# A change to a kernel

A Trainium2 kernel in raw Bass. Each change is traced through the code before it is run; then its result is given, and at the end why.

## The reference

~~~python
import numpy as np
import jax
import jax.numpy as jnp
def _softmax(x, axis=-1):
    return jax.nn.softmax(x, axis=axis)
def _gelu(x):
    return jax.nn.gelu(x, approximate=True)
def _silu(x):
    return jax.nn.silu(x)
def _sigmoid(x):
    return jax.nn.sigmoid(x)
def _layernorm(x, axis=-1, eps=1e-05):
    m = jnp.mean(x, axis=axis, keepdims=True)
    v = jnp.var(x, axis=axis, keepdims=True)
    return (x - m) / jnp.sqrt(v + eps)
def _scatter_add(tgt, idx, src, axis=0):
    return tgt.at[idx].add(src)
def _segment_sum(src, seg, n):
    return jax.ops.segment_sum(src, seg, n)
kernel_name = 'mk_adj_resnorm_d1_adj_r2_5c7c2e'
def setup_inputs(seed: int=0):
    np.random.seed(seed)
    _w = jnp.asarray
    def _rec_inputs():
        import jax
        import jax.numpy as jnp
        _gk = jax.random.key(seed)
        x = 7.22e-05 + 1 * jax.random.normal(jax.random.fold_in(_gk, 1), (1354, 512), jnp.float32)
        _a = jax.random.bernoulli(jax.random.fold_in(_gk, 2), 0.0014771, (1354, 1354))
        _a = jnp.logical_or(_a, jnp.swapaxes(_a, -1, -2))
        _a = jnp.logical_or(_a, jnp.eye(1354, dtype=bool))
        _af = _a.astype(jnp.float32)
        _d = jnp.maximum(_af.sum(-1), 1.0) ** (-0.5)
        _af = _af * _d[..., :, None] * _d[..., None, :]
        adj = _af
        return (x, adj)
    x, adj = _rec_inputs()
    def _L0_gnn_setup():
        import jax, jax.numpy as jnp
        import numpy as np
        N = 4096
        D = 512
        def adjacent_mat(adj):
            adj = adj + jnp.eye(adj.shape[0], dtype=adj.dtype)
            deg = jnp.sum(adj, axis=1)
            dinv = jnp.where(deg > 0, deg ** (-0.5), 0.0).astype(adj.dtype)
            return dinv[:, None] * adj * dinv[None, :]
        key = jax.random.key(seed)
        k1, k2 = jax.random.split(key)
        x = jax.random.normal(k1, (N, D), dtype=jnp.float32)
        Coefficient2 = 1e-08 * jnp.ones((N, N), dtype=jnp.float32)
        A = jax.random.uniform(k2, (N, N), dtype=jnp.float32)
        return {'x': x, 'Coefficient2': Coefficient2, 'A': A}
    _L0_gnn_all = _L0_gnn_setup()
    _L0_gnn_in = {k: v for k, v in _L0_gnn_all.items() if k in ()}
    del _L0_gnn_all
    return {'x': x, 'adj': adj}
def reference(x, adj):
    import jax
    import jax.numpy as jnp
    def _L0_gnn_ref(x, Coefficient2, A):
        import jax, jax.numpy as jnp
        import numpy as np
        N = 4096
        D = 512
        def adjacent_mat(adj):
            adj = adj + jnp.eye(adj.shape[0], dtype=adj.dtype)
            deg = jnp.sum(adj, axis=1)
            dinv = jnp.where(deg > 0, deg ** (-0.5), 0.0).astype(adj.dtype)
            return dinv[:, None] * adj * dinv[None, :]
        A_c = jax.lax.stop_gradient(A)
        adj = adjacent_mat((A_c + A_c.T) * 0.5)
        y = Coefficient2 @ adj
        y = y @ x
        return y
    x = _layernorm(x + _L0_gnn_ref(x, adj, adj), axis=-1)
    return x
_drawn_inputs = setup_inputs
def setup_inputs(seed=0):
    import zlib
    import numpy as np
    out = dict(_drawn_inputs(seed))
    spreads = {}
    factors = {}
    for name, (base, spread) in spreads.items():
        noise = np.random.default_rng([zlib.crc32(name.encode()), seed]).standard_normal(out[name].shape)
        drawn = base * np.exp(spread * noise) if base else spread * noise
        out[name] = jnp.asarray(drawn.astype(out[name].dtype))
    for name, factor in factors.items():
        out[name] = (out[name] * factor).astype(out[name].dtype)
    return out
~~~

## The kernel

This version passes the check below.

~~~python
import concourse.bass as bass
from concourse import mybir
from contextlib import ExitStack
def gcn_residual_layernorm_kernel(nc: bass.Bass, x: bass.AP, adj: bass.AP, adjt: bass.AP, out: bass.AP):
    fp32 = mybir.dt.float32
    f32r = mybir.dt.float32r
    ALU = mybir.AluOpType
    ACT = mybir.ActivationFunctionType
    P = 128
    N, D = x.shape
    NT = (N + P - 1) // P
    FULL = NT - 1
    T = FULL
    TAIL = N - FULL * P
    G1 = 8
    SW = G1 * P
    RW = N - SW
    EPS = 1e-5
    BIG = 1e38
    NRING = 8
    NOWN = 2
    NX = 5
    NSLOT = 3
    HW2 = 768
    TW = 1376
    SPLIT = 64
    KH = FULL // 2
    DUP1 = 48
    DUP2 = TAIL - DUP1
    WARM, WARM2 = 12, 10
    LOADS = [0, 1, 2, 3, 4, 5, 6, 7, T, 8, 9]
    PASS1 = [0, 1, 2, 3, 4, 5, 6, 7, 8, T, 9]
    PASS2 = [T, 0, 1, 2, 3, 4, 5, 6, 7, 8, 9]
    FULLS = list(range(FULL))
    LAST_ACC = [10, 8, 9]
    U_ORDER = [*range(G1), *LAST_ACC]
    AT_BANK = (3, 4, 5, 6)
    LAST_BANK = (7, 0)
    def rows(t):
        return TAIL if t == T else P
    def loaded(k):
        return LOADS.index(k)
    def bank2(m):
        return m - G1
    def u_slot(m):
        return (0, 1, T)[m - G1]
    def chunks(d):
        return ((0, 512), (512, SW), (SW, N)) if d == 0 else ((0, SW), (SW, N))
    def s_count(d):
        return sum(len(chunks(j)) for j in range(d + 1))
    def hi_pieces(k):
        return ((0, 256), (256, SW)) if k < 3 else ((0, SW),)
    def lo_pieces(k):
        return ((0, 256), (256, SW)) if k == 0 else ((0, SW),)
    def count(pieces, k, c0):
        return sum(len(pieces(j)) for j in FULLS[:k]) + [c[0] for c in pieces(k)].index(c0) + 1
    def all_of(pieces, k):
        return count(pieces, k, pieces(k)[-1][0])
    ctx = ExitStack()
    with ctx:
        def sb(name, shape, dt=fp32):
            return ctx.enter_context(nc.sbuf_tensor(name, shape, dt))
        def sem(name):
            return ctx.enter_context(nc.semaphore(name))
        w_hi = sb("w_hi", [P, NSLOT * SW], f32r)
        w_lo = sb("w_lo", [P, NSLOT * SW], f32r)
        v_hi = sb("v_hi", [P, NT, D], f32r)
        v_lo = sb("v_lo", [P, NT, D], f32r)
        v_x = sb("v_x", [P, D], f32r)
        t_hi = sb("t_hi", [P, TW], f32r)
        t_lo = sb("t_lo", [P, TW], f32r)
        with nc.sbuf_tensor("ring_early", [P, NRING - NOWN, N], fp32) as ring_early:
            pass
        u_hi = sb("u_hi", [P, G1, D], f32r)
        u_lo = sb("u_lo", [P, G1, D], f32r)
        xs = sb("xs", [P, NX, D])
        ring_own = sb("ring_own", [P, NOWN, N])
        AT = sb("AT", [P, NT, N])
        S2 = sb("S2", [P, FULL, RW])
        ident2 = sb("ident2", [P, P])
        sums = sb("sums", [P, NT, 3])
        sum01 = sb("sum01", [P, 1])
        deg = sb("deg", [P, NT])
        positive = sb("positive", [P, NT])
        power = sb("power", [P, NT])
        dinv = sb("dinv", [P, NT])
        mhalf = sb("mhalf", [P, 1])
        stats = sb("stats", [P, 2, 6])
        mv = sb("mv", [P, 2, 2])
        veps = sb("veps", [P, 2])
        rstd = sb("rstd", [P, 2])
        bank = [ctx.enter_context(nc.psum_tensor(f"bank{b}", [P, 512], fp32)) for b in range(8)]
        a_here = [sem(f"a_here{d}") for d in range(NT)]
        at_here = [sem(f"at_here{d}") for d in range(NT)]
        ca_here = [sem(f"ca_here{c}") for c in range(3)]
        ct_here = [sem(f"ct_here{c}") for c in range(3)]
        x_here = [sem(f"x_here{e}") for e in range(NX)]
        res_here = [sem(f"res_here{e}") for e in range(NX)]
        fills = sem("fills")
        zeroed = sem("zeroed")
        consts = sem("consts")
        diag_done = sem("diag_done")
        s_done = sem("s_done")
        sum_done = sem("sum_done")
        deg_done = sem("deg_done")
        mask_done = sem("mask_done")
        pow_done = sem("pow_done")
        dinv_done = sem("dinv_done")
        x_hi_done = sem("x_hi_done")
        x_lo_done = sem("x_lo_done")
        w_hi_done = sem("w_hi_done")
        w_lo_done = sem("w_lo_done")
        t_hi_done = sem("t_hi_done")
        t_lo_done = sem("t_lo_done")
        x_packed = sem("x_packed")
        t_packed = sem("t_packed")
        at_packed = sem("at_packed")
        u_packed = sem("u_packed")
        p1_done = sem("p1_done")
        p1_acc = sem("p1_acc")
        p2_done = sem("p2_done")
        p2_acc = sem("p2_acc")
        u_hi_done = sem("u_hi_done")
        u_lo_done = sem("u_lo_done")
        w2_hi_done = sem("w2_hi_done")
        w2_lo_done = sem("w2_lo_done")
        h_hi_done = sem("h_hi_done")
        h_lo_done = sem("h_lo_done")
        h_done = sem("h_done")
        last_done = sem("last_done")
        res_done = sem("res_done")
        stats_done = sem("stats_done")
        mean_done = sem("mean_done")
        veps_done = sem("veps_done")
        rstd_done = sem("rstd_done")
        ln_done = sem("ln_done")
        out_done = [sem(f"out_done{e}") for e in range(NX)]
        out_end = sem("out_end")
        block = ctx.enter_context(nc.Block())
        def words(ap):
            return ap.bitcast(fp32)
        def x_uses(e):
            return len(range(e, NT, NX))
        def x_landed(d):
            return 16 * (d // NX + 1) + (16 if LOADS[d] == T else 0)
        def res_landed(i):
            return 16 * (i // NX + 1) + (16 if i == T else 0)
        def ring_strip(d, p, c0, c1):
            r = d % NRING
            return ring_own[:p, r, c0:c1] if r < NOWN else ring_early[:p, r - NOWN, c0:c1]
        def u_part(hi, m):
            if m < G1:
                return (u_hi if hi else u_lo)[:, m, :]
            return (v_hi if hi else v_lo)[:, u_slot(m), :]
        def slot1(w, k, c0, c1):
            at = (k % NSLOT) * SW
            return w[:, at + c0:at + c1]
        def slot2(w, k):
            at = (NSLOT - 1) * SW + (k % 3) * RW
            return w[:, at:at + RW]
        def slot3(w, i, h, m):
            at = ((2 * i + h) % 4) * HW2
            return w[:, at:at + KH * m]
        @block.sync
        def _(sp):
            def load_x(d):
                k, e = LOADS[d], d % NX
                if d >= NX:
                    sp.wait_ge(x_hi_done, d - NX + 1)
                    sp.wait_ge(x_lo_done, d - NX + 1)
                load_rows(xs[:, e, :], x, k, x_here[e])
            def load_rows(dst, src, k, done):
                if k < FULL:
                    sp.dma_start(dst[0:P, :], src[k * P:(k + 1) * P, :]).then_inc(done, 16)
                else:
                    sp.dma_start(dst[0:SPLIT, :], src[k * P:k * P + SPLIT, :]).then_inc(done, 16)
                    sp.dma_start(dst[SPLIT:TAIL, :], src[k * P + SPLIT:N, :]).then_inc(done, 16)
            for c, (c0, c1) in enumerate(chunks(0)):
                sp.dma_start(ring_strip(0, P, c0, c1), adj[0:P, c0:c1]).then_inc(ca_here[c], 16)
            load_x(0)
            for d in range(1, NT):
                k = LOADS[d]
                if d >= NRING:
                    j = LOADS[d - NRING]
                    if j == T:
                        sp.wait_ge(t_hi_done, 1)
                        sp.wait_ge(t_lo_done, 1)
                    else:
                        sp.wait_ge(w_hi_done, all_of(hi_pieces, j))
                        sp.wait_ge(w_lo_done, all_of(lo_pieces, j))
                load_rows(ring_strip(d, P, 0, N), adj, k, a_here[d])
                load_rows(AT[:, k, :], adjt, k, at_here[d])
                load_x(d)
            def pack_high(hi, done):
                sp.dma_start(words(v_x[0:64, :]), words(hi[0:64, :])).then_inc(done, 16)
                sp.dma_start(words(v_x[64:TAIL, :]), words(hi[64:TAIL, :])).then_inc(done, 16)
            def pack_low(hi, lo, done):
                sp.dma_start(words(hi[TAIL:TAIL + DUP1, :]), words(lo[0:DUP1, :])).then_inc(done, 16)
                sp.dma_start(words(v_x[TAIL:TAIL + DUP2, :]), words(lo[DUP1:TAIL, :])).then_inc(done, 16)
            def pack_t(n, done):
                sp.wait_ge(t_hi_done, n)
                sp.wait_ge(t_lo_done, n)
                sp.dma_start(words(t_hi[TAIL:TAIL + DUP1, :N]), words(t_hi[0:DUP1, :N])).then_inc(done, 16)
                sp.dma_start(words(t_lo[TAIL:TAIL + DUP2, :N]), words(t_hi[DUP1:TAIL, :N])).then_inc(done, 16)
            def load_residual(i):
                load_rows(xs[:, i % NX, :], x, i, res_here[i % NX])
            sp.wait_ge(x_hi_done, loaded(T) + 1)
            sp.wait_ge(x_lo_done, loaded(T) + 1)
            pack_high(v_hi[:, T, :], x_packed)
            pack_low(v_hi[:, T, :], v_lo[:, T, :], x_packed)
            pack_t(1, t_packed)
            sp.wait_ge(x_hi_done, NT)
            sp.wait_ge(x_lo_done, NT)
            for i in range(NX):
                load_residual(i)
            pack_t(2, at_packed)
            sp.wait_ge(u_hi_done, G1 + 1)
            pack_high(v_hi[:, u_slot(T), :], u_packed)
            sp.wait_ge(u_lo_done, G1 + 1)
            pack_low(v_hi[:, u_slot(T), :], v_lo[:, u_slot(T), :], u_packed)
            for i in range(NT):
                p, e = rows(i), i % NX
                sp.wait_ge(ln_done, i + 1)
                p = min(p, SPLIT) if i == T else p
                sp.dma_start(out[i * P:i * P + p, :], xs[:p, e, :]).then_inc(out_done[e], 16)
                if i + NX < NT:
                    sp.wait_ge(out_done[e], 16 * (i // NX + 1))
                    load_residual(i + NX)
            for e in range(NX):
                sp.wait_ge(out_done[e], 16 * x_uses(e))
            sp.wait_ge(out_end, 16)
        @block.gpsimd
        def _(pool):
            nc.gpsimd.memset(ident2[:], 0.0).then_inc(fills, 1)
            nc.gpsimd.memset(mhalf[:], -0.5).then_inc(fills, 1)
            pool.wait_ge(fills, 2)
            nc.gpsimd.affine_select(out=ident2[:], in_=ident2[:], compare_op=ALU.not_equal, fill=2.0, base=0,
                                    pattern=[[-1, P]], channel_multiplier=1).then_inc(consts, 1)
            pool.wait_ge(consts, 1)
            for d in range(NT):
                k = LOADS[d]
                p, c = rows(k), k * P
                if d == 0:
                    pool.wait_ge(ca_here[0], 16)
                else:
                    pool.wait_ge(a_here[d], 16 if k < FULL else 32)
                nc.gpsimd.tensor_tensor(ring_strip(d, p, c, c + p), ring_strip(d, p, c, c + p), ident2[:p, :p],
                                        ALU.add).then_inc(diag_done, 1)
                pool.wait_ge(deg_done, d + 1)
                nc.gpsimd.tensor_tensor(power[:p, k:k + 1], deg[:p, k:k + 1], mhalf[:p, :],
                                        ALU.pow).then_inc(pow_done, 1)
            for i in range(NT):
                p, e = rows(i), i % 2
                pool.wait_ge(veps_done, i + 1)
                nc.gpsimd.tensor_tensor(rstd[:p, e:e + 1], veps[:p, e:e + 1], mhalf[:p, :],
                                        ALU.pow).then_inc(rstd_done, 1)
        def wait_slot1(eng, k):
            if k >= NSLOT:
                eng.wait_ge(p1_done, PASS1.index(k - NSLOT) + 1)
        def wait_slot2(eng, k):
            if k < 3:
                eng.wait_ge(p1_done, PASS1.index(FULL - 2) + 1)
            else:
                eng.wait_ge(p2_done, PASS2.index(k - 3) + 1)
        def wait_slot3(eng, i, h):
            if i == 0:
                eng.wait_ge(p1_acc, G1)
            elif i == 1:
                eng.wait_ge(p2_acc, 3)
            else:
                eng.wait_ge(h_done, 2 * i + h - 3)
        def at_source(i, h, m):
            return AT[:, h * KH:(h + 1) * KH, i * P:i * P + m]
        def at_part(w, i, h, m):
            return slot3(w, i, h, m).rearrange("p (k c) -> p k c", c=m)
        def wait_u(eng, m):
            if m < G1:
                eng.wait_ge(p1_acc, m + 1)
            else:
                eng.wait_ge(p2_acc, LAST_ACC.index(m) + 1)
        def u_bank(m):
            return bank[m] if m < G1 else bank[bank2(m)]
        @block.scalar
        def _(act):
            for c, (c0, c1) in enumerate(chunks(0)):
                act.dma_start(AT[:, 0, c0:c1], adjt[0:P, c0:c1]).then_inc(ct_here[c], 16)
            def x_high(d):
                k, e = LOADS[d], d % NX
                p = rows(k)
                act.wait_ge(x_here[e], x_landed(d))
                nc.scalar.activation(v_hi[:p, k, :], xs[:p, e, :], ACT.Copy, scale=0.5).then_inc(x_hi_done, 1)
            def w_high(d):
                k = LOADS[d]
                act.wait_ge(dinv_done, d + 1)
                if k == T:
                    nc.scalar.activation(t_hi[:TAIL, :N], ring_strip(d, TAIL, 0, N), ACT.Copy,
                                         scale=dinv[:TAIL, k:k + 1]).then_inc(t_hi_done, 1)
                    return
                wait_slot1(act, k)
                for c0, c1 in hi_pieces(k):
                    nc.scalar.activation(slot1(w_hi, k, c0, c1), ring_strip(d, P, c0, c1), ACT.Copy,
                                         scale=dinv[:, k:k + 1]).then_inc(w_hi_done, 1)
            def w2_high(k):
                wait_slot2(act, k)
                nc.scalar.activation(slot2(w_hi, k), S2[:, k, :], ACT.Copy,
                                     scale=dinv[:, k:k + 1]).then_inc(w2_hi_done, 1)
            def u_high(m):
                p = rows(m)
                wait_u(act, m)
                nc.scalar.activation(u_part(True, m)[:p, :], u_bank(m)[:p, :], ACT.Copy,
                                     scale=dinv[:p, m:m + 1]).then_inc(u_hi_done, 1)
            def at_high(i, h):
                m = rows(i)
                wait_slot3(act, i, h)
                nc.scalar.activation(at_part(w_hi, i, h, m), at_source(i, h, m), ACT.Copy).then_inc(h_hi_done, 1)
            for d in range(NT):
                x_high(d)
                w_high(d)
            act.wait_ge(dinv_done, NT)
            for k in range(3):
                w2_high(k)
            for m in range(G1):
                u_high(m)
            w2_high(3)
            w2_high(4)
            act.wait_ge(p2_done, 1)
            nc.scalar.activation(t_hi[:TAIL, :N], AT[:TAIL, T, :], ACT.Copy).then_inc(t_hi_done, 1)
            w2_high(5)
            at_high(0, 0)
            w2_high(6)
            at_high(0, 1)
            for k in range(7, FULL):
                w2_high(k)
            for m in LAST_ACC:
                u_high(m)
            for i in range(1, NT):
                for h in range(2):
                    at_high(i, h)
            act.wait_ge(ln_done, NT)
            act.dma_start(out[T * P + SPLIT:N, :], xs[SPLIT:TAIL, T % NX, :]).then_inc(out_end, 16)
        @block.vector
        def _(dve):
            for tile in (t_hi, t_lo, v_hi[:, T, :], v_x):
                nc.vector.memset(words(tile[96:P, :]), 0.0).then_inc(zeroed, 1)
            def form_s(d):
                k = LOADS[d]
                p = rows(k)
                dve.wait_ge(diag_done, d + 1)
                for c, (c0, c1) in enumerate(chunks(d)):
                    if d == 0:
                        dve.wait_ge(ca_here[c], 16)
                        dve.wait_ge(ct_here[c], 16)
                    else:
                        dve.wait_ge(a_here[d], 16 if k < FULL else 32)
                        dve.wait_ge(at_here[d], 16 if k < FULL else 32)
                    dst = S2[:, k, :] if c0 == SW and k < FULL else ring_strip(d, p, c0, c1)
                    nc.vector.scalar_tensor_tensor(dst, ring_strip(d, p, c0, c1), 1.0, AT[:p, k, c0:c1],
                                                   ALU.mult, ALU.add,
                                                   accum_out=sums[:p, k, c:c + 1]).then_inc(s_done, 1)
                    if d == 0 and c == 1:
                        dve.wait_ge(s_done, 2)
                        nc.vector.tensor_scalar(sum01[:, :], sums[:, 0, 0:1], sums[:, 0, 1:2], None,
                                                ALU.add).then_inc(sum_done, 1)
            def degree(d):
                k = LOADS[d]
                p = rows(k)
                dve.wait_ge(s_done, s_count(d))
                if d == 0:
                    dve.wait_ge(sum_done, 1)
                    first, second = sum01[:, :], sums[:, 0, 2:3]
                else:
                    first, second = sums[:p, k, 0:1], sums[:p, k, 1:2]
                nc.vector.tensor_scalar(deg[:p, k:k + 1], first, second, 0.5, ALU.add,
                                        ALU.mult).then_inc(deg_done, 1)
                dve.wait_ge(deg_done, d + 1)
                nc.vector.tensor_scalar(positive[:p, k:k + 1], deg[:p, k:k + 1], 0.0, None,
                                        ALU.is_gt).then_inc(mask_done, 1)
            def x_low(d):
                k, e = LOADS[d], d % NX
                p = rows(k)
                dve.wait_ge(x_hi_done, d + 1)
                nc.vector.scalar_tensor_tensor(v_lo[:p, k, :], xs[:p, e, :], 0.5, words(v_hi[:p, k, :]),
                                               ALU.mult, ALU.subtract).then_inc(x_lo_done, 1)
            def inverse(d):
                k = LOADS[d]
                p = rows(k)
                dve.wait_ge(pow_done, d + 1)
                dve.wait_ge(mask_done, d + 1)
                nc.vector.tensor_scalar(dinv[:p, k:k + 1], power[:p, k:k + 1], BIG, positive[:p, k:k + 1],
                                        ALU.min, ALU.mult).then_inc(dinv_done, 1)
            def w_low(d):
                k = LOADS[d]
                if k == T:
                    dve.wait_ge(t_hi_done, 1)
                    nc.vector.scalar_tensor_tensor(t_lo[:TAIL, :N], ring_strip(d, TAIL, 0, N), dinv[:TAIL, k:k + 1],
                                                   words(t_hi[:TAIL, :N]), ALU.mult,
                                                   ALU.subtract).then_inc(t_lo_done, 1)
                    return
                wait_slot1(dve, k)
                for c0, c1 in lo_pieces(k):
                    dve.wait_ge(w_hi_done, count(hi_pieces, k, c0) if k == 0 else all_of(hi_pieces, k))
                    nc.vector.scalar_tensor_tensor(slot1(w_lo, k, c0, c1), ring_strip(d, P, c0, c1),
                                                   dinv[:, k:k + 1], words(slot1(w_hi, k, c0, c1)), ALU.mult,
                                                   ALU.subtract).then_inc(w_lo_done, 1)
            def w2_low(k):
                wait_slot2(dve, k)
                dve.wait_ge(w2_hi_done, k + 1)
                nc.vector.scalar_tensor_tensor(slot2(w_lo, k), S2[:, k, :], dinv[:, k:k + 1],
                                               words(slot2(w_hi, k)), ALU.mult,
                                               ALU.subtract).then_inc(w2_lo_done, 1)
            def u_low(m):
                p = rows(m)
                dve.wait_ge(u_hi_done, U_ORDER.index(m) + 1)
                nc.vector.scalar_tensor_tensor(u_part(False, m)[:p, :], u_bank(m)[:p, :], dinv[:p, m:m + 1],
                                               words(u_part(True, m)[:p, :]), ALU.mult,
                                               ALU.subtract).then_inc(u_lo_done, 1)
            def at_low(i, h):
                m = rows(i)
                wait_slot3(dve, i, h)
                dve.wait_ge(h_hi_done, 2 * i + h + 1)
                nc.vector.tensor_tensor(at_part(w_lo, i, h, m), at_source(i, h, m), words(at_part(w_hi, i, h, m)),
                                        ALU.subtract).then_inc(h_lo_done, 1)
            def add_residual(i, b, n, c0=0, c1=D):
                p, e = rows(i), i % NX
                nc.vector.tensor_tensor(xs[:p, e, c0:c1], b[:p, c0:c1], xs[:p, e, c0:c1],
                                        ALU.add).then_inc(res_done, 1)
                dve.wait_ge(res_done, n + 1)
                nc.vector.bn_stats(stats[:p, n % 2, :], xs[:p, e, c0:c1]).then_inc(stats_done, 1)
            def residual(i):
                dve.wait_ge(res_here[i % NX], res_landed(i))
                dve.wait_ge(h_done, 2 * i + 2)
                add_residual(i, bank[AT_BANK[i % 4]], i)
            def normalise(i, st, n):
                p, e, g = rows(i), i % NX, i % 2
                dve.wait_ge(stats_done, n)
                nc.vector.bn_aggr(mv[:p, g, :], st).then_inc(mean_done, 1)
                dve.wait_ge(mean_done, i + 1)
                nc.vector.tensor_scalar(veps[:p, g:g + 1], mv[:p, g, 1:2], EPS, None, ALU.add).then_inc(veps_done, 1)
                dve.wait_ge(rstd_done, i + 1)
                nc.vector.tensor_scalar(xs[:p, e, :], xs[:p, e, :], mv[:p, g, 0:1], rstd[:p, g:g + 1],
                                        ALU.subtract, ALU.mult).then_inc(ln_done, 1)
            for d in range(NT):
                form_s(d)
                degree(d)
                if d >= 2:
                    w_low(d - 1)
                inverse(d)
                x_low(d)
                if d == 0:
                    w_low(0)
            w_low(NT - 1)
            dve.wait_ge(dinv_done, NT)
            for k in range(3):
                w2_low(k)
            for m in range(G1):
                u_low(m)
            w2_low(3)
            w2_low(4)
            dve.wait_ge(p2_done, 1)
            dve.wait_ge(t_hi_done, 2)
            nc.vector.tensor_tensor(t_lo[:TAIL, :N], AT[:TAIL, T, :], words(t_hi[:TAIL, :N]),
                                    ALU.subtract).then_inc(t_lo_done, 1)
            w2_low(5)
            at_low(0, 0)
            w2_low(6)
            at_low(0, 1)
            for k in range(7, FULL):
                w2_low(k)
            for m in LAST_ACC:
                u_low(m)
            at_low(1, 0)
            at_low(1, 1)
            for i in range(FULL):
                if i + 2 < NT:
                    at_low(i + 2, 0)
                residual(i)
                if i + 2 < NT:
                    at_low(i + 2, 1)
                normalise(i, stats[:, i % 2, :], i + 1)
            dve.wait_ge(res_here[FULL % NX], res_landed(FULL))
            for g in range(2):
                dve.wait_ge(last_done, g + 1)
                add_residual(FULL, bank[LAST_BANK[g]], FULL + g, g * D // 2, (g + 1) * D // 2)
            normalise(FULL, stats[:TAIL, :, :], NT + 1)
        @block.tensor
        def _(pe):
            def warm_up(n):
                for _ in range(n):
                    nc.tensor.matmul(bank[0][:, 0:P], ident2[:, :], ident2[:, :], start=True, stop=True)
            def product(dst, hi, lo, v_high, v_low, first, last):
                nc.tensor.matmul(dst, hi, v_high, start=first, stop=False)
                nc.tensor.matmul(dst, hi, v_low, start=False, stop=False)
                return nc.tensor.matmul(dst, lo, v_high, start=False, stop=last)
            def packed_product(dst, col, m, s, first, last, c0=0, c1=D):
                nc.tensor.matmul(dst, t_hi[:, col:col + m], v_hi[:, s, c0:c1], start=first, stop=False)
                return nc.tensor.matmul(dst, t_lo[:, col:col + m], v_x[:, c0:c1], start=False, stop=last)
            pe.wait_ge(consts, 1)
            warm_up(WARM)
            pe.wait_ge(ct_here[0], 16)
            warm_up(WARM2)
            for n, k in enumerate(PASS1):
                first, last = n == 0, n == NT - 1
                if k == T:
                    pe.wait_ge(zeroed, 4)
                    pe.wait_ge(x_packed, 64)
                    pe.wait_ge(t_packed, 32)
                    for m in range(G1):
                        ins = packed_product(bank[m][:, :], m * P, P, T, first, last)
                    ins.then_inc(p1_done, 1)
                    continue
                if last:
                    pe.wait_ge(x_lo_done, loaded(k) + 1)
                    pe.wait_ge(w_hi_done, all_of(hi_pieces, k))
                    pe.wait_ge(w_lo_done, all_of(lo_pieces, k))
                    for m in range(G1):
                        product(bank[m][:, :], slot1(w_hi, k, m * P, m * P + P), slot1(w_lo, k, m * P, m * P + P),
                                v_hi[:, k, :], v_lo[:, k, :], first, last).then_inc(p1_acc, 1)
                    continue
                pe.wait_ge(x_hi_done, loaded(k) + 1)
                for c0, c1 in hi_pieces(k):
                    pe.wait_ge(w_hi_done, count(hi_pieces, k, c0))
                    for m in range(c0 // P, c1 // P):
                        nc.tensor.matmul(bank[m][:, :], slot1(w_hi, k, m * P, m * P + P), v_hi[:, k, :],
                                         start=first, stop=False)
                    if c0 == 0:
                        pe.wait_ge(x_lo_done, loaded(k) + 1)
                    for m in range(c0 // P, c1 // P):
                        nc.tensor.matmul(bank[m][:, :], slot1(w_hi, k, m * P, m * P + P), v_lo[:, k, :],
                                         start=False, stop=False)
                for c0, c1 in lo_pieces(k):
                    pe.wait_ge(w_lo_done, count(lo_pieces, k, c0))
                    for m in range(c0 // P, c1 // P):
                        ins = nc.tensor.matmul(bank[m][:, :], slot1(w_lo, k, m * P, m * P + P), v_hi[:, k, :],
                                               start=False, stop=False)
                ins.then_inc(p1_done, 1)
            for n, k in enumerate(PASS2):
                first, last = n == 0, n == NT - 1
                if k < FULL:
                    pe.wait_ge(w2_hi_done, k + 1)
                    pe.wait_ge(w2_lo_done, k + 1)
                for m in LAST_ACC:
                    p, col = rows(m), (m - G1) * P
                    dst = bank[bank2(m)][:p, :]
                    if k == T:
                        pe.wait_ge(u_lo_done, bank2(m) + 1)
                        ins = packed_product(dst, SW + col, p, T, first, last)
                    else:
                        ins = product(dst, slot2(w_hi, k)[:, col:col + p], slot2(w_lo, k)[:, col:col + p],
                                      v_hi[:, k, :], v_lo[:, k, :], first, last)
                    if last:
                        ins.then_inc(p2_acc, 1)
                if not last:
                    ins.then_inc(p2_done, 1)
            def half(i, h, dst, first, c0=0, c1=D):
                m = rows(i)
                for k in range(h * KH, (h + 1) * KH):
                    if i == 0:
                        pe.wait_ge(u_lo_done, U_ORDER.index(k) + 1)
                    col = (k - h * KH) * m
                    ins = product(dst, slot3(w_hi, i, h, m)[:, col:col + m], slot3(w_lo, i, h, m)[:, col:col + m],
                                  u_part(True, k)[:, c0:c1], u_part(False, k)[:, c0:c1],
                                  first and k == 0, False)
                return ins
            for i in range(FULL):
                dst = bank[AT_BANK[i % 4]][:, :]
                if i < 4:
                    pe.wait_ge(u_lo_done, AT_BANK[i] + 1)
                else:
                    pe.wait_ge(res_done, i - 3)
                for h in range(2):
                    pe.wait_ge(h_hi_done, 2 * i + h + 1)
                    pe.wait_ge(h_lo_done, 2 * i + h + 1)
                    ins = half(i, h, dst, h == 0)
                    if h == 0:
                        ins.then_inc(h_done, 1)
                if i == 0:
                    pe.wait_ge(u_packed, 64)
                    pe.wait_ge(at_packed, 32)
                packed_product(dst, i * P, P, u_slot(T), False, True).then_inc(h_done, 1)
            pe.wait_ge(h_hi_done, 2 * NT)
            pe.wait_ge(h_lo_done, 2 * NT)
            for g in range(2):
                c0, c1 = g * D // 2, (g + 1) * D // 2
                dst = bank[LAST_BANK[g]][:TAIL, c0:c1]
                for h in range(2):
                    half(FULL, h, dst, h == 0, c0, c1)
                packed_product(dst, FULL * P, TAIL, u_slot(T), False, True, c0, c1).then_inc(last_done, 1)
_INS = ["x", "adj"]
def kernel(**inputs):
    import numpy as _np
    import concourse.bacc as _bacc
    from concourse import mybir as _mybir
    from concourse.bass_utils import run_bass_kernel_spmd as _run
    nc = _bacc.Bacc("TRN2", target_bir_lowering=False, num_devices=1)
    arrays, args = {}, []
    laid = {"x": inputs["x"], "adj": inputs["adj"], "adjt": _np.asarray(inputs["adj"]).T}
    for name in ("x", "adj", "adjt"):
        a = _np.ascontiguousarray(laid[name])
        arrays[f"in_{name}"] = a
        args.append(nc.dram_tensor(f"in_{name}", a.shape, _mybir.dt.from_np(a.dtype), kind="ExternalInput").ap())
    shape = inputs["x"].shape
    args.append(nc.dram_tensor("out", shape, _mybir.dt.from_np(_np.dtype("float32")), kind="ExternalOutput").ap())
    gcn_residual_layernorm_kernel(nc, *args)
    r = _run(nc, [arrays], core_ids=[0])
    return r.results[0]["out"]
~~~

## The check

Each version is built for the chip and then run in the instruction-level simulator with its race detector on. The run must end, and the outputs must be finite and agree with the reference within bounds. A version can fail by a data race, a semaphore race, a deadlock, NaN or inf, wrong values, a read of memory that it has not written, or a refusal by the build. The simulator fills memory that was never written with NaN and refuses most reads of bytes that still belong to an earlier tile.

## Change 1, to the kernel above

~~~diff
--- before.py
+++ after.py
@@ -28,8 +28,8 @@
     DUP1 = 48
     DUP2 = TAIL - DUP1
     WARM, WARM2 = 12, 10
-    LOADS = [0, 1, 2, 3, 4, 5, 6, 7, T, 8, 9]
-    PASS1 = [0, 1, 2, 3, 4, 5, 6, 7, 8, T, 9]
+    LOADS = [T, 0, 1, 2, 3, 4, 5, 6, 7, 8, 9]
+    PASS1 = [T, 0, 1, 2, 3, 4, 5, 6, 7, 8, 9]
     PASS2 = [T, 0, 1, 2, 3, 4, 5, 6, 7, 8, 9]
     FULLS = list(range(FULL))
     LAST_ACC = [10, 8, 9]
@@ -45,9 +45,10 @@
     def u_slot(m):
         return (0, 1, T)[m - G1]
     def chunks(d):
-        return ((0, 512), (512, SW), (SW, N)) if d == 0 else ((0, SW), (SW, N))
+        return ((0, 704), (704, N)) if d == 0 else ((0, SW), (SW, N))
     def s_count(d):
-        return sum(len(chunks(j)) for j in range(d + 1))
+        return 2 * (d + 1)
+    T_PIECES = ((0, 256), (256, N))
     def hi_pieces(k):
         return ((0, 256), (256, SW)) if k < 3 else ((0, SW),)
     def lo_pieces(k):
@@ -78,8 +79,7 @@
         AT = sb("AT", [P, NT, N])
         S2 = sb("S2", [P, FULL, RW])
         ident2 = sb("ident2", [P, P])
-        sums = sb("sums", [P, NT, 3])
-        sum01 = sb("sum01", [P, 1])
+        sums = sb("sums", [P, NT, 2])
         deg = sb("deg", [P, NT])
         positive = sb("positive", [P, NT])
         power = sb("power", [P, NT])
@@ -92,8 +92,8 @@
         bank = [ctx.enter_context(nc.psum_tensor(f"bank{b}", [P, 512], fp32)) for b in range(8)]
         a_here = [sem(f"a_here{d}") for d in range(NT)]
         at_here = [sem(f"at_here{d}") for d in range(NT)]
-        ca_here = [sem(f"ca_here{c}") for c in range(3)]
-        ct_here = [sem(f"ct_here{c}") for c in range(3)]
+        ca_here = [sem(f"ca_here{c}") for c in range(2)]
+        ct_here = [sem(f"ct_here{c}") for c in range(2)]
         x_here = [sem(f"x_here{e}") for e in range(NX)]
         res_here = [sem(f"res_here{e}") for e in range(NX)]
         fills = sem("fills")
@@ -101,7 +101,6 @@
         consts = sem("consts")
         diag_done = sem("diag_done")
         s_done = sem("s_done")
-        sum_done = sem("sum_done")
         deg_done = sem("deg_done")
         mask_done = sem("mask_done")
         pow_done = sem("pow_done")
@@ -142,7 +141,7 @@
         def x_uses(e):
             return len(range(e, NT, NX))
         def x_landed(d):
-            return 16 * (d // NX + 1) + (16 if LOADS[d] == T else 0)
+            return 16 * (d // NX + 1) + (16 if d % NX == loaded(T) % NX else 0)
         def res_landed(i):
             return 16 * (i // NX + 1) + (16 if i == T else 0)
         def ring_strip(d, p, c0, c1):
@@ -176,14 +175,15 @@
                     sp.dma_start(dst[0:SPLIT, :], src[k * P:k * P + SPLIT, :]).then_inc(done, 16)
                     sp.dma_start(dst[SPLIT:TAIL, :], src[k * P + SPLIT:N, :]).then_inc(done, 16)
             for c, (c0, c1) in enumerate(chunks(0)):
-                sp.dma_start(ring_strip(0, P, c0, c1), adj[0:P, c0:c1]).then_inc(ca_here[c], 16)
+                sp.dma_start(ring_strip(0, SPLIT, c0, c1), adj[T * P:T * P + SPLIT, c0:c1]).then_inc(ca_here[c], 16)
+                sp.dma_start(ring_own[SPLIT:TAIL, 0, c0:c1], adj[T * P + SPLIT:N, c0:c1]).then_inc(ca_here[c], 16)
             load_x(0)
             for d in range(1, NT):
                 k = LOADS[d]
                 if d >= NRING:
                     j = LOADS[d - NRING]
                     if j == T:
-                        sp.wait_ge(t_hi_done, 1)
+                        sp.wait_ge(t_hi_done, 2)
                         sp.wait_ge(t_lo_done, 1)
                     else:
                         sp.wait_ge(w_hi_done, all_of(hi_pieces, j))
@@ -198,7 +198,7 @@
                 sp.dma_start(words(hi[TAIL:TAIL + DUP1, :]), words(lo[0:DUP1, :])).then_inc(done, 16)
                 sp.dma_start(words(v_x[TAIL:TAIL + DUP2, :]), words(lo[DUP1:TAIL, :])).then_inc(done, 16)
             def pack_t(n, done):
-                sp.wait_ge(t_hi_done, n)
+                sp.wait_ge(t_hi_done, n + 1)
                 sp.wait_ge(t_lo_done, n)
                 sp.dma_start(words(t_hi[TAIL:TAIL + DUP1, :N]), words(t_hi[0:DUP1, :N])).then_inc(done, 16)
                 sp.dma_start(words(t_lo[TAIL:TAIL + DUP2, :N]), words(t_hi[DUP1:TAIL, :N])).then_inc(done, 16)
@@ -241,9 +241,9 @@
                 k = LOADS[d]
                 p, c = rows(k), k * P
                 if d == 0:
-                    pool.wait_ge(ca_here[0], 16)
+                    pool.wait_ge(ca_here[1], 32)
                 else:
-                    pool.wait_ge(a_here[d], 16 if k < FULL else 32)
+                    pool.wait_ge(a_here[d], 16)
                 nc.gpsimd.tensor_tensor(ring_strip(d, p, c, c + p), ring_strip(d, p, c, c + p), ident2[:p, :p],
                                         ALU.add).then_inc(diag_done, 1)
                 pool.wait_ge(deg_done, d + 1)
@@ -283,7 +283,8 @@
         @block.scalar
         def _(act):
             for c, (c0, c1) in enumerate(chunks(0)):
-                act.dma_start(AT[:, 0, c0:c1], adjt[0:P, c0:c1]).then_inc(ct_here[c], 16)
+                act.dma_start(AT[:SPLIT, T, c0:c1], adjt[T * P:T * P + SPLIT, c0:c1]).then_inc(ct_here[c], 16)
+                act.dma_start(AT[SPLIT:TAIL, T, c0:c1], adjt[T * P + SPLIT:N, c0:c1]).then_inc(ct_here[c], 16)
             def x_high(d):
                 k, e = LOADS[d], d % NX
                 p = rows(k)
@@ -293,8 +294,9 @@
                 k = LOADS[d]
                 act.wait_ge(dinv_done, d + 1)
                 if k == T:
-                    nc.scalar.activation(t_hi[:TAIL, :N], ring_strip(d, TAIL, 0, N), ACT.Copy,
-                                         scale=dinv[:TAIL, k:k + 1]).then_inc(t_hi_done, 1)
+                    for c0, c1 in T_PIECES:
+                        nc.scalar.activation(t_hi[:TAIL, c0:c1], ring_strip(d, TAIL, c0, c1), ACT.Copy,
+                                             scale=dinv[:TAIL, k:k + 1]).then_inc(t_hi_done, 1)
                     return
                 wait_slot1(act, k)
                 for c0, c1 in hi_pieces(k):
@@ -345,32 +347,24 @@
             def form_s(d):
                 k = LOADS[d]
                 p = rows(k)
-                dve.wait_ge(diag_done, d + 1)
                 for c, (c0, c1) in enumerate(chunks(d)):
+                    if d > 0 or c == 1:
+                        dve.wait_ge(diag_done, d + 1)
                     if d == 0:
-                        dve.wait_ge(ca_here[c], 16)
-                        dve.wait_ge(ct_here[c], 16)
+                        dve.wait_ge(ca_here[c], 32)
+                        dve.wait_ge(ct_here[c], 32)
                     else:
-                        dve.wait_ge(a_here[d], 16 if k < FULL else 32)
-                        dve.wait_ge(at_here[d], 16 if k < FULL else 32)
+                        dve.wait_ge(a_here[d], 16)
+                        dve.wait_ge(at_here[d], 16)
                     dst = S2[:, k, :] if c0 == SW and k < FULL else ring_strip(d, p, c0, c1)
                     nc.vector.scalar_tensor_tensor(dst, ring_strip(d, p, c0, c1), 1.0, AT[:p, k, c0:c1],
                                                    ALU.mult, ALU.add,
                                                    accum_out=sums[:p, k, c:c + 1]).then_inc(s_done, 1)
-                    if d == 0 and c == 1:
-                        dve.wait_ge(s_done, 2)
-                        nc.vector.tensor_scalar(sum01[:, :], sums[:, 0, 0:1], sums[:, 0, 1:2], None,
-                                                ALU.add).then_inc(sum_done, 1)
             def degree(d):
                 k = LOADS[d]
                 p = rows(k)
                 dve.wait_ge(s_done, s_count(d))
-                if d == 0:
-                    dve.wait_ge(sum_done, 1)
-                    first, second = sum01[:, :], sums[:, 0, 2:3]
-                else:
-                    first, second = sums[:p, k, 0:1], sums[:p, k, 1:2]
-                nc.vector.tensor_scalar(deg[:p, k:k + 1], first, second, 0.5, ALU.add,
+                nc.vector.tensor_scalar(deg[:p, k:k + 1], sums[:p, k, 0:1], sums[:p, k, 1:2], 0.5, ALU.add,
                                         ALU.mult).then_inc(deg_done, 1)
                 dve.wait_ge(deg_done, d + 1)
                 nc.vector.tensor_scalar(positive[:p, k:k + 1], deg[:p, k:k + 1], 0.0, None,
@@ -391,7 +385,7 @@
             def w_low(d):
                 k = LOADS[d]
                 if k == T:
-                    dve.wait_ge(t_hi_done, 1)
+                    dve.wait_ge(t_hi_done, 2)
                     nc.vector.scalar_tensor_tensor(t_lo[:TAIL, :N], ring_strip(d, TAIL, 0, N), dinv[:TAIL, k:k + 1],
                                                    words(t_hi[:TAIL, :N]), ALU.mult,
                                                    ALU.subtract).then_inc(t_lo_done, 1)
@@ -457,7 +451,7 @@
             w2_low(3)
             w2_low(4)
             dve.wait_ge(p2_done, 1)
-            dve.wait_ge(t_hi_done, 2)
+            dve.wait_ge(t_hi_done, 3)
             nc.vector.tensor_tensor(t_lo[:TAIL, :N], AT[:TAIL, T, :], words(t_hi[:TAIL, :N]),
                                     ALU.subtract).then_inc(t_lo_done, 1)
             w2_low(5)
@@ -496,16 +490,26 @@
                 return nc.tensor.matmul(dst, t_lo[:, col:col + m], v_x[:, c0:c1], start=False, stop=last)
             pe.wait_ge(consts, 1)
             warm_up(WARM)
-            pe.wait_ge(ct_here[0], 16)
+            pe.wait_ge(ct_here[0], 32)
             warm_up(WARM2)
             for n, k in enumerate(PASS1):
                 first, last = n == 0, n == NT - 1
                 if k == T:
-                    pe.wait_ge(zeroed, 4)
-                    pe.wait_ge(x_packed, 64)
-                    pe.wait_ge(t_packed, 32)
+                    pe.wait_ge(x_hi_done, 1)
                     for m in range(G1):
-                        ins = packed_product(bank[m][:, :], m * P, P, T, first, last)
+                        for j, (c0, c1) in enumerate(T_PIECES):
+                            if c0 == m * P:
+                                pe.wait_ge(t_hi_done, j + 1)
+                        nc.tensor.matmul(bank[m][:, :], t_hi[:TAIL, m * P:m * P + P], v_hi[:TAIL, T, :],
+                                         start=True, stop=False)
+                    pe.wait_ge(x_lo_done, 1)
+                    for m in range(G1):
+                        nc.tensor.matmul(bank[m][:, :], t_hi[:TAIL, m * P:m * P + P], v_lo[:TAIL, T, :],
+                                         start=False, stop=False)
+                    pe.wait_ge(t_lo_done, 1)
+                    for m in range(G1):
+                        ins = nc.tensor.matmul(bank[m][:, :], t_lo[:TAIL, m * P:m * P + P], v_hi[:TAIL, T, :],
+                                               start=False, stop=False)
                     ins.then_inc(p1_done, 1)
                     continue
                 if last:
@@ -533,6 +537,9 @@
                         ins = nc.tensor.matmul(bank[m][:, :], slot1(w_lo, k, m * P, m * P + P), v_hi[:, k, :],
                                                start=False, stop=False)
                 ins.then_inc(p1_done, 1)
+            pe.wait_ge(zeroed, 4)
+            pe.wait_ge(x_packed, 64)
+            pe.wait_ge(t_packed, 32)
             for n, k in enumerate(PASS2):
                 first, last = n == 0, n == NT - 1
                 if k < FULL:
~~~

### Trace

1. Hunks in order, with N=1354, NT=11, T=10, TAIL=74, SW=1024, RW=330.
 - `LOADS`, `PASS1`: the tail moves to first place.
 - `chunks(0)` becomes (0,704),(704,1354). `s_count` is 2(d+1). `T_PIECES` is new.
 - `sums` shrinks to [P,NT,2]. `sum01` and `sum_done` go. `ca_here`/`ct_here` go from 3 semaphores to 2.
 - `x_landed` adds 16 for every d on the tail's semaphore.
 - SP: the first loads bring tail rows of `adj` into ring slot 0. The slot-reuse wait and `pack_t` use higher `t_hi_done` counts.
 - Pool: the diagonal waits change.
 - ACT: the first DMAs fill `AT[:TAIL,T]`. `t_hi` is written in two pieces.
 - DVE: `form_s`, `degree`, and the `t_hi_done` waits in `w_low` and before the second `t_lo`.
 - PE: the warm-up wait is 32. The T step of pass 1 uses three unpacked matmuls on banks 0–7. The waits for packing move before `PASS2`.

2. Do the first loads cover what is read? Slot 0 gets partitions 0–63 and 64–73 of both column chunks, each chunk adding 16+16=32 to `ca_here[c]`. `AT[:SPLIT,T]` and `AT[SPLIT:TAIL,T]` add 32 to `ct_here[c]`. All DVE waits ask for 32, the full total, so no partial DMA count can pass. Row 0 of AT now comes from the SP loop at d=1, where k=0. The loop covers d=1..10, hence k=0..9, each a full 128 rows adding 16, which matches `a_here[d], 16` and `at_here[d], 16`. AT row T beyond partition 73 is never read: `at_source` takes k blocks 0–9, and the other reads say `:TAIL`.

3. Can DVE collide with Pool on the diagonal? Pool adds into slot 0 columns 1280–1353 after `ca_here[1]` reaches 32, and these lie in chunk 1. DVE's chunk 0 writes columns 0–703 in place without `diag_done`, so the columns are disjoint. Chunk 1 waits for `diag_done` 1. For d>0, both chunks wait for `diag_done` d+1. Closed.

4. Degree: `s_done` is 2 after d=0 and 22 after d=10, as `s_count` says. `sums[:74,10,0:2]` are both written at d=0. For d>=1, chunk c0=1024 goes to `S2[:,k,:]`. At d=0 the second chunk starts at 704 and k=T, so both go to the ring, where `w_high(0)` reads 0..N after `dinv_done` 1. No reader of `sum_done` is left.

5. x semaphores: `x_here[0]` carries d=0 (32), d=5 (48), d=10 (64). The formula gives 16+16=32, 32+16=48, 48+16=64. For e=1..4 it gives 16 and 32. The d=5 DMA is issued after `x_hi_done` 1 and `x_lo_done` 1, so its increments cannot help the wait for 32. For d=5 the strip's first readers are also finished.

6. `t_hi_done` counts: two pieces give 1 and 2, and the second tail activation gives 3. Readers: SP slot reuse 2, `pack_t(1)` 2, `pack_t(2)` 3, `w_low` 2, late DVE 3, PE 1 at m=0 and 2 at m=2 (column 256). Banks 2–7 use columns up to 1023, inside piece two. Every site is shifted.

7. Ring reuse: d=8 reuses slot 0 after T, with `t_hi_done` 2 and `t_lo_done` 1. Pool's diagonal and DVE's sum precede these through `diag_done` and `dinv_done`. d=9 waits for w of k=0, d=10 for w of k=1. `w_hi_done` rises in the order k=0..9, which is still the load order. `ring_early` (6·1354·4=32496 bytes) sits under `u_hi`/`u_lo` (32768 bytes); it holds d=2..7 and d=10. `u_high(0)` waits for `p1_acc` 1, given only after w for k=9 (d=10) is done, so all ring strips have been consumed.

8. w slots: k=3 waits for `PASS1.index(0)+1`=2, the count after T and k=0. k=9 waits for index(6)+1=8. `wait_slot2` for k<3 asks for index(8)+1=10. Is 10 reached? `p1_done` rises at n=0..9, ten times, the tenth being k=8, the last user of slot 2. Reached exactly, and the order is right.

9. Deadlock at the start? DVE d=0: sums, degree, `inverse(0)`, `x_low(0)`, `w_low(0)`. ACT: `x_high(0)`, `w_high(0)` after `dinv_done` 1. PE T needs x_hi 1, t_hi 2, x_lo 1, t_lo 1, all produced by these. At d=1 DVE's `x_low(1)` waits for ACT `x_high(1)`, which follows `w_high(0)` and otherwise needs only its x load. At d=4, form and degree come before `w_low(3)`, k=2, which needs no slot wait. At d=5, `w_low(4)`, k=3, needs `p1_done` 2, supplied by w for k=0. No cycle.

10. PE T step: `t_hi[:TAIL, ...]` by `v_hi[:TAIL,T,:]`, K=74, M=128, 512 columns, one bank each, SBUF operands starting at partition 0. Both are f32r tiles written by ACT or DVE in that dtype; `v_lo[:74,T]` is written by `x_low(0)`. The hi/lo products are the three that `product` makes. `start=True` is used once per bank; k=0 now has first False and adds. The PSUM page says start clears the whole bank's bits over the quadrants written, and each bank holds one group here. The warm-up writes to bank 0 come from the same engine earlier, and matmuls complete in program order.

11. Does packing collide with the unpacked reads? `pack_low` writes `v_hi[74:122,T]`, and `pack_t(1)` writes `t_hi[74:122]` and `t_lo[74:100]`. PE's pass 1 reads partitions 0–73 only. The DMAs only read those partitions otherwise. Disjoint, so nothing needs ordering. The memsets at 96–127 overlap the packed writes: SP waits for `x_lo_done` 1, from a DVE instruction after the four memsets. The Trainium skill calls the VectorE queue strict FIFO but warns that DRAIN is not a visibility fence. Is more needed? SP has by then also waited for `x_lo_done` 6 and `w_lo_done`, many DVE instructions later, behind DVE's own waits on completed sums, so the memsets are complete.

12. Pass 2's T step reads all 128 partitions. Before it PE waits for `zeroed` 4, `x_packed` 64 (four DMAs) and `t_packed` 32 (two). Partitions 0–73 were written at d=0, the rest by packing and memset (v_x: 0–73, 74–99, 96–127; t_lo the same). SP reaches the packing after d=10's waits on w of k=1 and `x_hi_done`/`x_lo_done` 6, none of which needs pass 2. The second `t_hi` write waits for `p2_done` 1, behind `t_packed`, so the pack DMAs have finished reading.

13. Weighing: counts, slot reuse, coverage and arithmetic all close. The riskiest new access is PE's unpacked read of `t_hi`/`v_hi` beside the packing DMAs; it is closed by the `:TAIL` slices against writes from partition 74, with `pe.wait_ge(t_packed, 32)` ahead of the packed read. A small doubt remains about the memset ordering seen by the race detector. The forecast is a pass.

Verdict before the run: it passes the check (chance of passing: 90 in 100).

### Result

The version passed the check. It also gave the right result on a Trainium2 chip.

## Why change 1 passed

A near version failed with a semaphore race:

~~~text
SemaphoreRace: PE (I-887) waits for semaphore $124 ct_here0 >= 16, which can be met by Activation (I-251) (incremented it to 16) and also by Activation (I-252) (incremented it to 32): on hardware the wait may pass after either.
~~~

From that version to this one:

~~~diff
--- before.py
+++ after.py
@@ -491,5 +491,5 @@
             pe.wait_ge(consts, 1)
             warm_up(WARM)
-            pe.wait_ge(ct_here[0], 16)
+            pe.wait_ge(ct_here[0], 32)
             warm_up(WARM2)
             for n, k in enumerate(PASS1):
~~~

At d=0 the tail rows reach each chunk of `AT` through two ACT transfers, one for `AT[:SPLIT,T]` and one for `AT[SPLIT:TAIL,T]`. Both add 16 to the same `ct_here[c]`, so only 32 means that both have landed.

`pe.wait_ge(ct_here[0], 32)` asks for that total, as DVE's `dve.wait_ge(ct_here[c], 32)` does. In the near version PE asked for 16. The message says that this wait can be met by Activation I-251 or by I-252. PE (I-887) therefore had no definite event to wait for.

The rule comes from the message. The Trainium skill's DMA page supports it: engines finish independently, so two in-flight DMAs on one semaphore can fill a partial count with a mixture of increments. In the kernel before the change, one ACT transfer fed `ct_here[0]`, so 16 was the full total there.

The wait only places the second warm-up. `warm_up` reads `ident2` and writes `bank[0]`, and pass 1 later starts that bank afresh. The printed code thus suggests no wrong data from a count of 16, but the near version on a chip was not run.

The real tail data is guarded separately: `pe.wait_ge(x_hi_done, 1)`, the per-piece `t_hi_done` waits, `x_lo_done` and `t_lo_done` precede the matmuls that need them, and `:TAIL` keeps these clear of the packing writes.

The trace in hindsight. The forecast was right. Step 2 comes closest to the deciding point: two transfers give 32, "so no partial DMA count can pass". It draws this only for DVE; PE's warm-up wait, where the near version failed, appears only in step 1 and is never tested.

Step 12's "Partitions 0–73 were written at d=0" is false for `v_x`: `pack_high` writes them after the load loop. Its own parenthesis lists them, and `x_packed` 64 covers them.

Step 13's doubt about the memsets is settled for this build by the simulator pass; the chip run gave a right result. Steps 5 to 8 recount correctly: 32, 48 and 64 on `x_here[0]`; 32496 against 32768 bytes; ten `p1_done` increments.

To carry over. When one DMA is split into two that increment the same semaphore, and the second's increments are ordered after neither the first's nor the wait, raise every wait on it to the new full total, including a wait on another engine that only times a warm-up and guards no data.
